# A change to a kernel

A Trainium2 kernel in raw Bass. Each change is traced through the code before it is run; then its result is given, and at the end why.

## The inputs

The reference program's inputs, by name, type and shape:

~~~text
x: float32 [16, 256, 256]
cond_1024: float32 [16, 256]
fside_BxS_0: float32 [16, 256]
mask_BxS_bk0: bool [16, 256]
L0_cond_ada_w: float32 [256, 1536]
L0_cond_ada_b: float32 [1536]
L0_cond_ssm_w1: float32 [256, 256]
L0_cond_ssm_b1: float32 [256]
L0_cond_ssm_w2: float32 [256, 256]
L0_cond_ssm_b2: float32 [256]
L0_cond_ff_w1: float32 [256, 512]
L0_cond_ff_b1: float32 [512]
L0_cond_ff_w2: float32 [512, 256]
L0_cond_ff_b2: float32 [256]
L1_cond_W_mod: float32 [256, 1536]
L1_cond_b_mod: float32 [1536]
L1_cond_W_qkv: float32 [256, 3072]
L1_cond_W_out: float32 [1024, 256]
L1_cond_b_out: float32 [256]
L1_cond_W1: float32 [256, 1024]
L1_cond_b1: float32 [1024]
L1_cond_W2: float32 [1024, 256]
L1_cond_b2: float32 [256]
L2_cond_ada_w: float32 [256, 768]
L2_cond_ada_b: float32 [768]
L2_cond_ssm_w1: float32 [256, 256]
L2_cond_ssm_b1: float32 [256]
L2_cond_ssm_w2: float32 [256, 256]
L2_cond_ssm_b2: float32 [256]
L2_cond_bwd_w1: float32 [256, 256]
L2_cond_bwd_b1: float32 [256]
L2_cond_bwd_w2: float32 [256, 256]
L2_cond_bwd_b2: float32 [256]
L2_cond_ffada_w: float32 [256, 768]
L2_cond_ffada_b: float32 [768]
L2_cond_ff_w1: float32 [256, 512]
L2_cond_ff_b1: float32 [512]
L2_cond_ff_w2: float32 [512, 256]
L2_cond_ff_b2: float32 [256]
L3_cond_Wq: float32 [256, 256]
L3_cond_bq: float32 [256]
L3_cond_Wk: float32 [256, 256]
L3_cond_bk: float32 [256]
L3_cond_Wv: float32 [256, 256]
L3_cond_bv: float32 [256]
L3_cond_W1: float32 [256, 1024]
L3_cond_b1: float32 [1024]
L3_cond_W2: float32 [1024, 256]
L3_cond_b2: float32 [256]
L3_cond_Wc: float32 [512, 1536]
L3_cond_bc: float32 [1536]
L3_cond_ln1_g: float32 [256]
L3_cond_ln1_b: float32 [256]
L3_cond_ln2_g: float32 [256]
L3_cond_ln2_b: float32 [256]
~~~

## The kernel

This version passes the check below. Parts that the changes do not touch are left out, as marked.

~~~python
from contextlib import ExitStack
import concourse.bass as bass
from concourse import mybir
ALU = mybir.AluOpType
ACT = mybir.ActivationFunctionType
F32 = mybir.dt.float32
F32R = mybir.dt.float32r
I32 = mybir.dt.int32
U8 = mybir.dt.uint8
AX_X = mybir.AxisListType.X
P = 128
BATCH, SEQ, D = 16, 256, 256
TPB = SEQ // P
DC = D // P
ROWW = TPB * D
HEADS, DH = 16, 64
INNER = HEADS * DH
PAIRS = HEADS // 2
GB = 2
GROUPS = BATCH // GB
GW = GB * SEQ
NPH = 8
L1_ATTN, L2_SSM, L3_ATTN, L3_FF = 2, 4, 6, 7
HID = {0: 256, 1: 512, 3: 1024, 4: 512, 5: 512, 7: 1024}
ACTF = {0: ACT.Gelu, 1: ACT.Gelu_apprx_tanh, 3: ACT.Gelu, 4: ACT.Gelu, 5: ACT.Gelu_apprx_tanh, 7: ACT.Gelu}
EPS = [1e-6, 1e-6, 1e-5, 1e-5, 1e-6, 1e-6, 1e-5, 1e-5]
def bass_cond_blocks(nc, t, out):
    def two(w1, w2):
        return [(t[w1], "w1", 0, 0), (t[w2], "w2", 0, 0)]
    PARTS = {
# ... lines 31 to 42 left out
    SLICES = [1] + [GROUPS if p - 1 in HID else BATCH for p in range(1, NPH)]
    SLICE_BASE = [sum(SLICES[:p]) for p in range(NPH + 1)]
    LOAD_BASE = [sum(16 * len(PARTS[q]) * SLICES[q] for q in range(p)) for p in range(NPH + 1)]
    ADA = [("L0_cond_ada_w", "L0_cond_ada_b", 0), ("L1_cond_W_mod", "L1_cond_b_mod", 0),
           ("L2_cond_ada_w", "L2_cond_ada_b", 0), ("L2_cond_ffada_w", "L2_cond_ffada_b", 0),
           ("L3_cond_Wc", "L3_cond_bc", 1)]
    COND = [(0, 0, 1, 2, "L0_cond_ssm_b2"), (0, 3, 4, 5, "L0_cond_ff_b2"),
# ... lines 50 to 52 left out
    BIASES = {0: ["L0_cond_ssm_b1"], 1: ["L0_cond_ff_b1"], 3: ["L1_cond_b1"],
              4: ["L2_cond_ssm_b1", "L2_cond_bwd_b1"], 5: ["L2_cond_ff_b1"],
              6: ["L3_cond_bq", "L3_cond_bk"], 7: ["L3_cond_b1"]}
    VEC_SRC, BIAS_AT, LN_AT = [], {}, {}
    def vec_rows(src):
        at = sum(v.shape[0] // P for v in VEC_SRC)
        VEC_SRC.append(src)
        return at
# ... lines 61 to 65 left out
    NVEC = sum(v.shape[0] // P for v in VEC_SRC)
    NC = BATCH * DC
    def before(per):
        return [sum(per(q) for q in range(p)) for p in range(NPH + 1)]
    CHUNK_BASE = before(lambda q: GROUPS * HID[q] // P if q in HID else 0)
    GROUP_BASE = before(lambda q: GROUPS if q in HID else 0)
    gate_scratch = nc.dram_tensor("gate_scratch", (NPH, BATCH, 2 * D), F32).ap()
    ctx = ExitStack()
    with ctx:
        def sb(name, shape, dt=F32, scope=ctx):
            return scope.enter_context(nc.sbuf_tensor(name, shape, dt))
        def sem(name):
            return ctx.enter_context(nc.semaphore(name))
# ... lines 79 to 103 left out
        HRING = 4
# ... lines 105 to 131 left out
        def weight_tile(name, words, front, others):
            scope = ExitStack()
            sb(f"{name}_front", [P, front], scope=scope)
            made = [sb(n, shape, scope=scope) for n, shape in others]
            scope.close()
            return sb(name, [P, words], F32R), made
# ... lines 138 to 147 left out
        WA, WB = [wahi, walo], [wbhi, wblo]
# ... lines 149 to 153 left out
        bank = [ctx.enter_context(nc.psum_tensor(f"bank{i}", [P, 512], F32)) for i in range(8)]
        T_BANKS = [bank[7], bank[6]]
        C_BANK = bank[6]
        def w_tiles(p):
            W = WA if p % 2 == 0 else WB
            n1 = DC * W1_COLS[p]
            v1 = [w[:, 0:n1].rearrange("p (k m) -> p k m", k=DC) for w in W]
            if not W2_CHUNKS[p]:
                return v1, None
            v2 = [w[:, n1:n1 + W2_CHUNKS[p] * D].rearrange("p (k m) -> p k m", m=D) for w in W]
            return v1, v2
        pro_loads = sem("pro_loads"); x_loaded = sem("x_loaded"); mask_rows = sem("mask_rows"); cond_tp = sem("cond_tp"); cond_cols = sem("cond_cols")
        consts = sem("consts"); ident_zero = sem("ident_zero"); silu_ready = sem("silu_ready"); x_rest = sem("x_rest")
        c_loaded = sem("c_loaded"); c_mm = sem("c_mm"); c_done = sem("c_done"); c_stored = sem("c_stored")
        c_step = sem("c_step"); ada_loaded = [sem(f"ada_loaded{m}") for m in range(len(ADA))]
        w_loaded = sem("w_loaded"); w_hi = sem("w_hi"); w_lo = sem("w_lo")
        phase_end = sem("phase_end")
        gate_loaded = [sem(f"gate_loaded{i}") for i in range(2 * GB)]
        ln_stats_s = sem("ln_stats"); ln_mv = sem("ln_mv"); ln_ve = sem("ln_ve"); ln_rstd = sem("ln_rstd")
        ln_xn = sem("ln_xn"); ln_tp = sem("ln_tp"); ln_nf = sem("ln_nf"); ln_lo = sem("ln_lo")
        u_mm = sem("u_mm"); h_act = sem("h_act"); h_lo = sem("h_lo")
# ... lines 175 to 187 left out
        ENGINES = 4
        def end_phase(eng, p, signs=True):
            if signs:
                eng.drain().then_inc(phase_end, 1)
            eng.wait_ge(phase_end, ENGINES * (p + 2))
        def xs(b):
            return x[:, bass.ds(b * ROWW, ROWW)]
        def split3(pe, dst, lhs, rhs, start, stop):
            pe.matmul(dst, lhs[1], rhs[0], start=start, stop=False, skip_group_check=True)
            pe.matmul(dst, lhs[0], rhs[1], start=False, stop=False, skip_group_check=True)
            return pe.matmul(dst, lhs[0], rhs[0], start=False, stop=stop, skip_group_check=True)
        def slice_views(p, s):
# ... lines 200 to 209 left out
            return views
        def weights_load(sp, p, s):
            if p < NPH:
                if p > 0:
                    sp.wait_ge(w_lo, SLICE_BASE[p] + s)
                for src, st, _, _ in slice_views(p, s):
                    sp.dma_start(st, src).then_inc(w_loaded, 16)
        def weights_hi(dve, p, s):
            if p < NPH:
                views = slice_views(p, s)
                dve.wait_ge(w_loaded, LOAD_BASE[p] + 16 * len(views) * (s + 1))
                dve.memset(spacer[:, 0:1], 0.0)
                for _, st, hi, _ in views:
                    last = dve.tensor_copy(hi, st)
                last.then_inc(w_hi, 1)
        def weights_lo(pool, p, s):
            if p < NPH:
                pool.wait_ge(w_hi, SLICE_BASE[p] + s + 1)
                for _, st, hi, lo in slice_views(p, s):
                    last = pool.tensor_tensor(lo, st, hi.bitcast(F32), ALU.subtract)
                last.then_inc(w_lo, 1)
        def sets(p):
            return 1 if p == L1_ATTN else GB
        def ln_stats(dve, p, b, j):
            u = p * BATCH + b
            for k in range(TPB):
                last = dve.bn_stats(stats[j][:, k, :], x[:, bass.ds(b * ROWW + k * D, D)])
            last.then_inc(ln_stats_s, 1)
            dve.wait_ge(ln_stats_s, u + 1)
            if not early(u, sets(p)):
                dve.wait_ge(ln_xn, u + 1 - sets(p))
            dve.memset(spacer[:, 1:2], 0.0)
            for k in range(TPB):
                last = dve.bn_aggr(meanvar[j][:, k, :], stats[j][:, k, :])
            last.then_inc(ln_mv, 1)
            dve.wait_ge(ln_mv, u + 1)
            dve.tensor_scalar(vareps[j][:, :], meanvar[j][:, :, 1], EPS[p], None, ALU.add).then_inc(ln_ve, 1)
        def ln_rsqrt(pool, p, b, j):
            pool.wait_ge(ln_ve, p * BATCH + b + 1)
            pool.tensor_tensor(rstd[j][:, :], vareps[j][:, :], mhalf[:, :], ALU.pow).then_inc(ln_rstd, 1)
        def ln_norm(dve, p, b, j):
            u = p * BATCH + b
            dve.wait_ge(ln_rstd, u + 1)
            if not early(u, sets(p)):
                dve.wait_ge(ln_tp, u + 1 - sets(p))
            for k in range(TPB):
                last = dve.tensor_scalar(xn[j][:, k * D:(k + 1) * D], x[:, bass.ds(b * ROWW + k * D, D)],
                                         meanvar[j][:, k, 0:1], rstd[j][:, k:k + 1], ALU.subtract, ALU.mult)
            last.then_inc(ln_xn, 1)
        def t_bank(p, j):
            if p == L1_ATTN:
                return bank[1]
            return T_BANKS[0] if p == 0 else T_BANKS[j]
        def ln_transpose(pe, p, b, j):
            u = p * BATCH + b
            pe.wait_ge(ln_xn, u + 1)
            pe.wait_ge(ln_nf, u if p == 0 else u + 1 - sets(p))
            T = t_bank(p, j)
            for c in range(DC):
                for k in range(TPB):
                    last = pe.transpose(T[:, c * SEQ + k * P:c * SEQ + (k + 1) * P],
                                        xn[j][:, k * D + c * P:k * D + (c + 1) * P], ident[:, :])
            last.then_inc(ln_tp, 1)
        def ln_modulate(act, p, b, j, hi):
            u = p * BATCH + b
            T = t_bank(p, j)
# ... lines 276 to 284 left out
        def ln_rest(dve, p, b, j, hi, lo):
            dve.wait_ge(ln_nf, p * BATCH + b + 1)
            dve.tensor_tensor(lo, nf[j][:, :].rearrange("p (c r) -> p c r", c=DC), hi.bitcast(F32),
                              ALU.subtract).then_inc(ln_lo, 1)
        def early(n, k):
            return isinstance(n, int) and n < k
        PHASES_OF = [[p for p in range(NPH) if COND[p][0] == m] for m in range(len(ADA))]
        STEPS = []
        for m in range(len(ADA)):
            STEPS += [("rows", m, at, min(512, widths[m] - at)) for at in range(0, widths[m], 512)]
            STEPS.append(("turn", m, 0, 0))
        TURN = [STEPS.index(("turn", m, 0, 0)) for m in range(len(ADA))]
        FIRST = TURN[0] + 1
        STORED = [sum(2 * len(PHASES_OF[q]) for q in range(m + 1)) for m in range(len(ADA))]
        C_LOADS = [sum(1 + len(PHASES_OF[q]) + (L2_SSM in PHASES_OF[q]) for q in range(m + 1))
                   for m in range(len(ADA))]
        def cond_step_tensor(pe, k):
            kind, m, at, w = STEPS[k]
# ... lines 303 to 324 left out
        def cond_step_vector(dve, k):
            def then(ins):
                c_steps[0] += 1
                ins.then_inc(c_step, 1)
                dve.wait_ge(c_step, c_steps[0])
# ... lines 330 to 342 left out
            for n, p in enumerate(PHASES_OF[m]):
                ga = crow[:, COND[p][3] * D:(COND[p][3] + 1) * D]
                own = b2row[:, n * D:(n + 1) * D]
                if p == L3_FF:
                    dve.tensor_copy(gbrow[:, n * D:(n + 1) * D], own)
                else:
# ... lines 349 to 363 left out
        def cond_loads(sp, m):
            if m:
                sp.wait_ge(c_done, TURN[m - 1] + 1)
            sp.dma_start(abrow[:, 0:widths[m]], t[ADA[m][1]].partition_broadcast(BATCH)).then_inc(c_loaded, 16)
            for n, p in enumerate(PHASES_OF[m]):
                sp.dma_start(b2row[:, n * D:(n + 1) * D], t[COND[p][4]].partition_broadcast(BATCH)).then_inc(c_loaded, 16)
                if p == L2_SSM:
                    sp.dma_start(bwdrow[:, :], t["L2_cond_bwd_b2"].partition_broadcast(BATCH)).then_inc(c_loaded, 16)
        def cond_store(sp, m):
            sp.wait_ge(c_done, TURN[m] + 1)
            for n, p in enumerate(PHASES_OF[m]):
                ga = COND[p][3]
                sp.dma_start(gate_scratch[p, :, 0:D], crow[:, ga * D:(ga + 1) * D]).then_inc(c_stored, 16)
                sp.dma_start(gate_scratch[p, :, D:2 * D], gbrow[:, n * D:(n + 1) * D]).then_inc(c_stored, 16)
        def cond_tensor(pe, slot):
            if FIRST + slot < len(STEPS):
                cond_step_tensor(pe, FIRST + slot)
        def cond_vector(dve, slot):
            if FIRST + slot < len(STEPS):
                cond_step_vector(dve, FIRST + slot)
        def cond_sync(sp, g):
            for m in range(1, len(ADA)):
                if (TURN[m] - FIRST) // 2 == g:
                    cond_store(sp, m)
                    if m + 1 < len(ADA):
                        cond_loads(sp, m + 1)
            if g == GROUPS - 1:
                sp.wait_ge(c_stored, 16 * STORED[-1])
        U_BANKS, Y_BANKS = bank[0:2], [bank[2:4], bank[4:6]]
        LOOK = 2
        def chunks(p):
            return HID[p] // P
        def ahead_of(p):
            return LOOK // chunks(p) + 1 if chunks(p) <= LOOK else 1
        def chunk_no(p, g, c):
            return CHUNK_BASE[p] + chunks(p) * g + c
        def ring(p, i, c):
            return (chunks(p) * i + c) % HRING
        def ff_hidden(pe, p, g, i, c):
            w1, _ = w_tiles(p)
            n = chunk_no(p, g, c)
            if c == 0:
                pe.wait_ge(ln_lo, p * BATCH + GB * g + GB)
            if not early(n, 2):
                pe.wait_ge(h_act, n - 1)
            for k in range(DC):
                last = split3(pe, U_BANKS[c % 2][:, :], [w[:, k, c * P:(c + 1) * P] for w in w1],
                              [m[:, k, :] for m in nT[i]], k == 0, k == DC - 1)
            last.then_inc(u_mm, 1)
        def ff_activate(act, p, g, i, c):
            n, r = chunk_no(p, g, c), ring(p, i, c)
            act.wait_ge(u_mm, n + 1)
            if not early(n, HRING):
                act.wait_ge(h_lo, n + 1 - HRING)
                act.wait_ge(w2_mm, n + 1 - HRING)
            at = BIAS_AT[p] + c
            for dst in (hf[r], hh[r]):
                last = act.activation(dst[:, :], U_BANKS[c % 2][:, :], ACTF[p], bias=vecs[:, at:at + 1])
            last.then_inc(h_act, 1)
        def ff_rest(dve, p, g, i, c):
            n, r = chunk_no(p, g, c), ring(p, i, c)
            dve.wait_ge(h_act, n + 1)
            dve.tensor_tensor(hl[r][:, :], hf[r][:, :], hh[r][:, :].bitcast(F32), ALU.subtract).then_inc(h_lo, 1)
        def ff_output(pe, p, g, i, c):
            _, w2 = w_tiles(p)
            n, r4 = chunk_no(p, g, c), ring(p, i, c)
            pe.wait_ge(h_lo, n + 1)
            if c == 0 and not early(GROUP_BASE[p] + g, 2):
                pe.wait_ge(y_taken, GB * (GROUP_BASE[p] + g - 1))
            for r in range(GB * TPB):
                last = split3(pe, Y_BANKS[i][r // TPB][:, (r % TPB) * D:(r % TPB + 1) * D],
                              [h[:, r * P:(r + 1) * P] for h in (hh[r4], hl[r4])],
                              [w[:, c, :] for w in w2], c == 0 and r % TPB == 0, c == chunks(p) - 1)
            last.then_inc(w2_mm, 1)
        def gate_row(i, j, half):
            return gates[:, GB * i + j, half * D:(half + 1) * D].unsqueeze(1).to_broadcast([P, TPB, D])
        def gate_count(p, g, i):
            return 8 * (GROUP_BASE[p] + g - i) + 16
        def rows_of(tile):
            return tile.rearrange("p (k d) -> p k d", k=TPB)
        def ff_take(dve, p, g, i):
            for j in range(GB):
                dve.wait_ge(w2_mm, chunk_no(p, g + 1, 0))
                dve.wait_ge(gate_loaded[GB * i + j], gate_count(p, g, i))
                if not early(GROUP_BASE[p] + g, 1):
                    dve.wait_ge(x_new, GB * (GROUP_BASE[p] + g))
                half = 1 if p == L3_FF else 0
                dve.tensor_tensor(rows_of(upd[:, j, :]), rows_of(Y_BANKS[i][j][:, :]), gate_row(i, j, half),
                                  ALU.add if half else ALU.mult).then_inc(y_taken, 1)
        def ff_add(dve, p, g, i):
            for j in range(GB):
                n = GB * (GROUP_BASE[p] + g) + j
                b = GB * g + j
                if p == L3_FF:
                    dve.wait_ge(gated2, n - GB * GROUP_BASE[L3_FF] + 1)
                    dve.tensor_tensor(xs(b), xs(b), act2[:, j, :], ALU.add).then_inc(x_new, 1)
                    continue
                dve.wait_ge(y_taken, n + 1)
                dve.wait_ge(xb_ready, n + 1)
                if p == L2_SSM:
                    dve.memset(spacer[:, 2 + j:3 + j], 0.0)
                    dve.tensor_copy(act2[:, j, :], xs(b))
                    dve.tensor_copy(mcur[:, j, :], maski[:, bass.ds(b * TPB, TPB)])
                    dve.tensor_tensor(upd[:, j, :], upd[:, j, :], xb[:, j, :], ALU.add).then_inc(x_tmp, 1)
                    dve.wait_ge(x_tmp, 2 * b + 1)
                    dve.memset(spacer[:, 4 + j:5 + j], 0.0)
                    for k in range(TPB):
                        last = dve.copy_predicated(act2[:, j, k * D:(k + 1) * D],
                                                   mcur[:, j, k:k + 1].to_broadcast([P, D]),
                                                   upd[:, j, k * D:(k + 1) * D])
                    last.then_inc(x_tmp, 1)
                    dve.wait_ge(x_tmp, 2 * b + 2)
                    dve.memset(spacer[:, 6 + j:7 + j], 0.0)
                    dve.tensor_copy(xs(b), act2[:, j, :]).then_inc(x_new, 1)
                else:
                    dve.tensor_tensor(xs(b), upd[:, j, :], xb[:, j, :], ALU.add).then_inc(x_new, 1)
        def ff_gelu2(act, p, g):
            for j in range(GB):
                act.wait_ge(y_taken, GB * (GROUP_BASE[p] + g) + j + 1)
                act.activation(act2[:, j, :], upd[:, j, :], ACT.Gelu).then_inc(gelu2, 1)
        def ff_gate2(pool, p, g, i):
            for j in range(GB):
                pool.wait_ge(gate_loaded[GB * i + j], gate_count(p, g, i))
                pool.wait_ge(gelu2, GB * g + j + 1)
                pool.tensor_tensor(rows_of(act2[:, j, :]), rows_of(act2[:, j, :]), gate_row(i, j, 0),
                                   ALU.mult).then_inc(gated2, 1)
        def nT_unit(i, j):
            return [m[:, :, j * SEQ:(j + 1) * SEQ] for m in nT[i]]
        def ln_unit(name, eng, p, g, i, j):
            b = GB * g + j
            hi, lo = nT_unit(i, j)
            if name == "tensor":
                ln_transpose(eng, p, b, j)
            if name == "scalar":
                if not early(g, 2):
                    eng.wait_ge(u_mm, chunk_no(p, g - 1, 0))
                ln_modulate(eng, p, b, j, [hi[:, c, :] for c in range(DC)])
            if name == "vector":
                ln_rest(eng, p, b, j, hi, lo)
        def ff_body(name):
            def body(eng, p, g, i, left):
                C, ah = chunks(p), ahead_of(p)
                in_prev = left < GROUPS - 1
                la = (i + ah) % 2
                units = [(g + ah, la, j) for j in range(GB)] if left >= ah else []
                norms = [(GB * (g + ah + 1) + j, j) for j in range(GB)] if left >= ah + 1 else []
                for c in range(C):
                    k = c + LOOK
                    nxt = (g + k // C, (i + k // C) % 2, k % C) if k // C <= left else None
                    if name == "tensor":
                        for u in (units if C > GB and c == 0 else units[c:c + 1] if C <= GB else []):
                            ln_unit(name, eng, p, *u)
                        if nxt:
                            ff_hidden(eng, p, *nxt)
                        if p == 0:
                            cond_tensor(eng, C * g + c)
                        ff_output(eng, p, g, i, c)
                    if name == "scalar":
                        if c < len(units):
                            ln_unit(name, eng, p, *units[c])
                        if nxt:
                            ff_activate(eng, p, *nxt)
                        if p == L3_FF and c == 1 and in_prev:
                            ff_gelu2(eng, p, g - 1)
                    if name == "vector":
                        if c == 0 and in_prev:
                            ff_take(eng, p, g - 1, 1 - i)
                        if c < len(units):
                            ln_unit(name, eng, p, *units[c])
                        if nxt:
                            ff_rest(eng, p, *nxt)
                        if c == min(C - 1, 3 if p == L3_FF else 1) and in_prev:
                            ff_add(eng, p, g - 1, 1 - i)
                        if p == 0:
                            cond_vector(eng, C * g + c)
                        if C > GB and 2 <= c < 4:
                            for b, j in norms:
                                (ln_stats if c == 2 else ln_norm)(eng, p, b, j)
                if C <= GB and name == "vector":
                    if p == 0 and g == 0:
                        eng.wait_ge(x_rest, 16)
                    for b, j in norms:
                        ln_stats(eng, p, b, j)
                    for b, j in norms:
                        ln_norm(eng, p, b, j)
                if name == "vector":
                    weights_hi(eng, p + 1, g)
                    if left == 0:
                        ff_take(eng, p, g, i)
                        ff_add(eng, p, g, i)
                if name == "scalar" and left == 0 and p == L3_FF:
                    ff_gelu2(eng, p, g)
                if name == "gpsimd":
                    if p == L3_FF:
                        if in_prev:
                            ff_gate2(eng, p, g - 1, 1 - i)
                    else:
                        for j in range(GB):
                            eng.wait_ge(gate_loaded[GB * i + j], gate_count(p, g, i))
                            if not early(GROUP_BASE[p] + g, 1):
                                eng.wait_ge(x_new, GB * (GROUP_BASE[p] + g))
                            eng.tensor_tensor(rows_of(xb[:, j, :]), rows_of(xs(GB * g + j)), gate_row(i, j, 1),
                                              ALU.add).then_inc(xb_ready, 1)
                    for b, j in norms:
                        ln_rsqrt(eng, p, b, j)
                    weights_lo(eng, p + 1, g)
                    if left == 0 and p == L3_FF:
                        ff_gate2(eng, p, g, i)
                if name == "sync":
                    for j in range(GB):
                        if not early(GROUP_BASE[p] + g, 2):
                            eng.wait_ge(x_new, GB * (GROUP_BASE[p] + g - 1))
                        if p == 0 and g == 0 and j == 0:
                            eng.wait_ge(c_stored, 16 * STORED[0])
                        eng.dma_start(gates[:, GB * i + j, :],
                                      gate_scratch[p, bass.ds(GB * g + j, 1), :].to_broadcast([P, 2 * D])
                                      ).then_inc(gate_loaded[GB * i + j], 16)
                    weights_load(eng, p + 1, g)
                    if p == 0:
                        cond_sync(eng, g)
                    if p == L3_FF:
                        if in_prev:
                            x_store(eng, p, g - 1)
                        if left == 0:
                            x_store(eng, p, g)
            return body
        def x_store(sp, p, g):
            for j in range(GB):
                b = GB * g + j
                sp.wait_ge(x_new, GB * (GROUP_BASE[p] + g) + j + 1)
                sp.dma_start(out[bass.ds(b, 1), :, :].rearrange("b (k p) d -> p (b k) d", p=P),
                             xs(b).rearrange("p (k d) -> p k d", k=TPB)).then_inc(x_stored, 16)
        def ff_start(name, eng, p):
            ah = ahead_of(p)
            for g in range(ah + 1):
                for j in range(GB):
                    if name == "vector":
                        if p == 0 and g > 0:
                            eng.wait_ge(x_rest, 16)
                        ln_stats(eng, p, GB * g + j, j)
                    if name == "gpsimd":
                        ln_rsqrt(eng, p, GB * g + j, j)
                if name == "vector":
                    for j in range(GB):
                        ln_norm(eng, p, GB * g + j, j)
                if g < ah:
                    for j in range(GB):
                        ln_unit(name, eng, p, g, g % 2, j)
                if g == 0:
                    for c in range(LOOK):
                        f = {"tensor": ff_hidden, "scalar": ff_activate, "vector": ff_rest}.get(name)
                        if f:
                            f(eng, p, 0, 0, c)
        def ff_phase(name, eng, p):
            body = ff_body(name)
            ff_start(name, eng, p)
            if p == 0:
                for g in range(GROUPS):
                    body(eng, p, g, g % 2, GROUPS - 1 - g)
                return
            for g in range(2):
                body(eng, p, g, g, GROUPS - 1 - g)
            with eng.Fori(1, GROUPS // 2 - 1) as pair:
                for i in range(2):
                    body(eng, p, 2 * pair + i, i, 2)
            for g in range(GROUPS - 2, GROUPS):
                body(eng, p, g, g % 2, GROUPS - 1 - g)
        PROJ, SB_, PTB, OB, YB = bank[0:2], bank[2:4], (bank[4], bank[7]), bank[5], bank[6]
        PROJ_AT = {1: ("qk", 3), 2: ("v", 1, 0), 3: ("qk", 4), 4: ("v", 1, 1), 5: ("qk", 5), 7: ("qk", 6), 9: ("qk", 7),
                   11: ("qk", 0), 12: ("v", 0, 0), 13: ("qk", 1), 14: ("v", 0, 1), 15: ("qk", 2)}
        PROJ_SLOTS = sorted(PROJ_AT)
        NPROJ = len(PROJ_AT)
        LN_SLOT = 10
        AHEAD = [s for s in PROJ_SLOTS if s > LN_SLOT]
        LAST_OWN = 9
        SCALE = float(DH) ** -0.5
        A = L1_ATTN
        def proj_tensor(pe, b, s):
            what = PROJ_AT[s]
            k = len(AHEAD) + NPROJ * b + PROJ_SLOTS.index(s)
            own = b + 1 if s > LN_SLOT else b
            ring = PROJ[PROJ_SLOTS.index(s) % 2]
            (w, _), cols = w_tiles(A), what[1]
            pe.wait_ge(ln_lo, A * BATCH + own + 1)
            if not (isinstance(k, int) and k < 2):
                pe.wait_ge(proj_ev, k - 1)
            if what[0] == "qk":
                for h in range(2):
                    for c in range(DC):
                        col = h * INNER + cols * P
                        last = split3(pe, ring[:, h * SEQ:(h + 1) * SEQ], [v[:, c, col:col + P] for v in w],
                                      [m[:, c, :] for m in aT], c == 0, c == DC - 1)
            else:
                _, half, tile = what
                col = 2 * INNER + half * 512
# ... lines 659 to 662 left out
        def item(b, s):
            what = PROJ_AT[s]
            own = b + 1 if s > LN_SLOT else b
            return PAIRS * own + what[1] if what[0] == "qk" else 2 * TPB * own + 2 * what[1] + what[2]
        def proj_scalar(act, b, s):
            what, n = PROJ_AT[s], item(b, s)
            k = len(AHEAD) + NPROJ * b + PROJ_SLOTS.index(s)
            act.wait_ge(proj_mm, k + 1)
            if what[0] == "qk":
# ... lines 672 to 679 left out
        def v_slice(what):
            return [m[:, what[2], what[1] * 512:(what[1] + 1) * 512] for m in vv]
        def proj_vector(dve, b, s):
            what, n = PROJ_AT[s], item(b, s)
            k = len(AHEAD) + NPROJ * b + PROJ_SLOTS.index(s)
            dve.wait_ge(proj_ev, k + 1)
            if what[0] == "qk":
# ... lines 687 to 702 left out
                def lo(dst, src, hi):
                    return pool.tensor_tensor(dst, src, hi.bitcast(F32), ALU.subtract)
# ... lines 705 to 724 left out
        def PAIRS_OF(H, h):
            return H // 2 if isinstance(H, int) else (H_B[0] * PAIRS + h // 2)
        H_B = [0]
# ... lines 728 to 755 left out
        def prob_scale1(act, H, i, dst, base):
            act.wait_ge(rinv_ready, base + H + 1)
            act.activation(dst[:, 1, :], dst[:, 1, :], ACT.Copy, scale=rinv[i][:, 1:2]).then_inc(prob_ready1, 1)
# ... lines 759 to 770 left out
        def pt_read(act, H, i, base):
            n = base + H
            act.wait_ge(pt_mm, n + 1)
            if not early(n, 2):
                act.wait_ge(pv_mm, n - 1)
            act.activation(pt[i][0][:, :], PTB[i][:, :], ACT.Copy).then_inc(pt_hi, 1)
        def pt_rest(dve, H, i, base):
            dve.wait_ge(pt_hi, base + H + 1)
            dve.tensor_tensor(pt[i][1][:, :], PTB[i][:, :], pt[i][0][:, :].bitcast(F32), ALU.subtract
                              ).then_inc(pt_lo, 1)
# ... lines 781 to 790 left out
        def o_read(act, H, h, pair):
            act.wait_ge(pv_mm, H + 1)
            if not early(pair, 2):
                act.wait_ge(o_lo, pair - 1)
            j, i = h % 2, h // 2 % 2
            act.activation(of[i][j * DH:(j + 1) * DH, :], OB[0:DH, j * SEQ:(j + 1) * SEQ],
                           ACT.Copy).then_inc(o_ev, 1)
        def o_split(dve, pair, i):
            dve.wait_ge(o_ev, 2 * pair + 2)
            if not early(pair, 2):
                dve.wait_ge(out_mm, pair - 1)
            dve.tensor_copy(oT[i][0][:, :], of[i][:, :]).then_inc(o_hi, 1)
        def o_rest(pool, pair, i):
            pool.wait_ge(o_hi, pair + 1)
            pool.tensor_tensor(oT[i][1][:, :], of[i][:, :], oT[i][0][:, :].bitcast(F32),
                               ALU.subtract).then_inc(o_lo, 1)
# ... lines 807 to 825 left out
        def res_gpsimd(pool, b, n):
            pool.wait_ge(agate_loaded, 16 * (n + 1))
            if not early(n, 1):
                pool.wait_ge(ax_new, n)
            row = agate[:, D:2 * D].unsqueeze(1).to_broadcast([P, TPB, D])
            pool.tensor_tensor(axb[:, :].rearrange("p (k d) -> p k d", k=TPB),
                               xs(b).rearrange("p (k d) -> p k d", k=TPB), row, ALU.add
                               ).then_inc(axb_ready, 1)
        def gate_load(sp, p, b, n):
            if not early(n, 1):
                sp.wait_ge(ax_new, n)
            sp.dma_start(agate[:, :], gate_scratch[p, bass.ds(b, 1), :].to_broadcast([P, 2 * D])
                         ).then_inc(agate_loaded, 16)
        aT_hi = [aT[0][:, c, :] for c in range(DC)]
        def mh_slots(b, first, last):
            for i in range(HEADS):
                def head(o):
                    h = i + o
                    if (h < 0 and first) or (h >= HEADS and last):
                        return None
                    return (HEADS * b + h, h % HEADS)
                yield i, head(2), head(0), head(-1), head(1)
        def mh_projected(name, eng, b, i, first, last):
            s = (i - 1) % HEADS
            if s in PROJ_AT and not (i == 0 and first) and not (last and i > LN_SLOT):
                f = {"scalar": proj_scalar, "vector": proj_vector, "gpsimd": proj_gpsimd}
                f[name](eng, b if i else b - 1, s)
        def mh_tensor(pe, b, first, last):
            for i, ahead, now, prev, _ in mh_slots(b, first, last):
                if i == LN_SLOT and not last:
                    pe.wait_ge(proj_ev, len(AHEAD) + NPROJ * b + PROJ_SLOTS.index(LAST_OWN))
                    ln_transpose(pe, A, b + 1, 0)
                if ahead:
                    H_B[0] = b + 1 if i + 2 >= HEADS else b
                    scores(pe, *ahead)
                prob_transpose(pe, now[0], prob[i % 2], i % 2, 0)
                if prev:
                    own = b if i else b - 1
                    head_values(pe, *prev, 2 * TPB * own + (2 if prev[1] < 8 else 4))
                if i in PROJ_AT and not (last and i > LN_SLOT):
                    proj_tensor(pe, b, i)
                if i % 2 == 0 and (i >= 4 or not first):
                    j = (i // 2 - 2) % PAIRS
                    own = b if i >= 4 else b - 1
                    out_project(pe, PAIRS * own + j, j, own)
            if last:
                head_values(pe, HEADS * b + 15, 15, 2 * TPB * b + 4)
                out_project(pe, PAIRS * b + 6, 6, b)
                out_project(pe, PAIRS * b + 7, 7, b)
        def mh_scalar(act, b, first, last):
            for i, ahead, now, prev, nxt in mh_slots(b, first, last):
                if nxt:
                    prob_scale1(act, nxt[0], (i + 1) % 2, prob[(i + 1) % 2], 0)
                mh_projected("scalar", act, b, i, first, last)
                if i == LN_SLOT and not last:
                    act.wait_ge(proj_mm, len(AHEAD) + NPROJ * b + PROJ_SLOTS.index(LAST_OWN) + 1)
                    ln_modulate(act, A, b + 1, 0, aT_hi)
                pt_read(act, now[0], i % 2, 0)
                if ahead:
                    score_exp(act, ahead[0], SB_[i % 2], i % 2, prob[i % 2], SCALE, 0)
                if prev:
                    own = b if i else b - 1
                    o_read(act, *prev, PAIRS * own + prev[1] // 2)
            if last:
                o_read(act, HEADS * b + 15, 15, PAIRS * b + 7)
        def mh_vector(dve, b, first, last):
            for i, ahead, now, prev, nxt in mh_slots(b, first, last):
                if nxt:
                    prob_scale(dve, nxt[0], (i + 1) % 2, prob[(i + 1) % 2], 0)
                if i % 2 and (i > 1 or not first):
                    o_split(dve, *mh_pair(b, i))
                if i == 6 and not last:
                    ln_norm(dve, A, b + 1, 0)
                if ahead:
                    score_max(dve, ahead[0], SB_[i % 2][:, :], i % 2, SCALE, 0)
                mh_projected("vector", dve, b, i, first, last)
                if i == LN_SLOT and not last:
                    ln_rest(dve, A, b + 1, 0, aT[0][:, :, :], aT[1][:, :, :])
                pt_rest(dve, now[0], i % 2, 0)
                if i == 4 and not last:
                    ln_stats(dve, A, b + 1, 0)
                if i == 3 and not first:
                    res_vector(dve, A, b - 1, YB, out_mm, PAIRS * b, b - 1)
                if i == 7:
                    weights_hi(dve, A + 1, b)
            if last:
                o_split(dve, PAIRS * b + 7, 1)
                res_vector(dve, A, b, YB, out_mm, PAIRS * b + PAIRS, b)
        def mh_pair(b, i):
            j = (i - 3) // 2
            return PAIRS * (b if j >= 0 else b - 1) + j % PAIRS, j % 2
        def mh_gpsimd(pool, b, first, last):
            for i, ahead, now, prev, nxt in mh_slots(b, first, last):
                if i % 2 and (i > 1 or not first):
                    o_rest(pool, *mh_pair(b, i))
                mh_projected("gpsimd", pool, b, i, first, last)
                if i == 5 and not last:
                    ln_rsqrt(pool, A, b + 1, 0)
                if i == 7:
                    weights_lo(pool, A + 1, b)
                if i == 9:
                    res_gpsimd(pool, b, b)
            if last:
                o_rest(pool, PAIRS * b + 7, 1)
        def mh_sync(sp, b, first, last):
            gate_load(sp, A, b, b)
            weights_load(sp, A + 1, b)
        def mh_start(name, eng):
            if name == "tensor":
                ln_transpose(eng, A, 0, 0)
            if name == "scalar":
                ln_modulate(eng, A, 0, 0, aT_hi)
            if name == "vector":
                eng.memset(qz[0][0][:, :].bitcast(F32), 0.0)
                eng.memset(qz[0][1][:, :].bitcast(F32), 0.0)
                eng.memset(qz[1][0][:, :].bitcast(F32), 0.0)
                eng.memset(qz[1][1][:, :].bitcast(F32), 0.0).then_inc(zeros, 1)
                eng.wait_ge(zeros, 1)
                ln_stats(eng, A, 0, 0)
                ln_norm(eng, A, 0, 0)
                ln_rest(eng, A, 0, 0, aT[0][:, :, :], aT[1][:, :, :])
            if name == "gpsimd":
                ln_rsqrt(eng, A, 0, 0)
            f = {"tensor": proj_tensor, "scalar": proj_scalar, "vector": proj_vector, "gpsimd": proj_gpsimd}
            for s in AHEAD:
                f[name](eng, -1, s)
            for h in range(2):
                if name == "tensor":
                    scores(eng, h, h)
                if name == "vector":
                    score_max(eng, h, SB_[h][:, :], h, SCALE, 0)
                if name == "scalar":
                    score_exp(eng, h, SB_[h], h, prob[h], SCALE, 0)
            if name == "vector":
                prob_scale(eng, 0, 0, prob[0], 0)
            if name == "scalar":
                prob_scale1(eng, 0, 0, prob[0], 0)
        def mh_phase(eng, body):
            body(eng, 0, True, False)
            with eng.Fori(1, BATCH - 1) as b:
                body(eng, b, False, False)
            body(eng, BATCH - 1, False, True)
        QB, KB, VB, S1, O1 = bank[0], bank[1], bank[2], bank[3], bank[5]
        S6 = L3_ATTN
        SCALE1 = float(D) ** -0.5
        H0 = HEADS * BATCH
        V0 = 2 * TPB * BATCH
        qk1, kk1 = qz
        vv1 = [[m[:, 0, i * ROWW:(i + 1) * ROWW] for m in vv] for i in range(2)]
        a1 = [[m[:, :, :] for m in aT],
              [m[:, 1, 0:ROWW].rearrange("p (c r) -> p c r", c=DC) for m in vv]]
        def sh_qk(pe, b, j, which):
            (w, _) = w_tiles(S6)
            pe.wait_ge(ln_lo, S6 * BATCH + b + 1)
            B, lo, s = ((QB, q_lo, b_q), (KB, k_lo, b_k))[which]
            if not early(b, 1):
                pe.wait_ge(lo, b)
            for m in range(DC):
                for c in range(DC):
                    col = which * D + m * P
                    last = split3(pe, B[:, m * SEQ:(m + 1) * SEQ], [v[:, c, col:col + P] for v in w],
                                  [a[:, c, :] for a in a1[j]], c == 0, c == DC - 1)
            last.then_inc(s, 1)
        def sh_v(pe, b, j):
            (w, _) = w_tiles(S6)
            pe.wait_ge(v_lo, V0 + b)
            for r in range(TPB):
                for c in range(DC):
                    last = split3(pe, VB[:, r * D:(r + 1) * D], [a[:, c, r * P:(r + 1) * P] for a in a1[j]],
                                  [v[:, c, 2 * D:3 * D] for v in w], c == 0, c == DC - 1)
            last.then_inc(b_v, 1)
        def sh_scores(pe, b):
            pe.wait_ge(q_lo, b + 1)
            pe.wait_ge(k_lo, b + 1)
            pe.wait_ge(exp_ready, H0 + b)
            for q in range(TPB):
                for c in range(DC):
                    last = split3(pe, S1[:, q * SEQ:(q + 1) * SEQ],
                                  [m[:, c * SEQ + q * P:c * SEQ + (q + 1) * P] for m in qk1],
                                  [m[:, c * SEQ:(c + 1) * SEQ] for m in kk1], c == 0, c == DC - 1)
            last.then_inc(s_mm, 1)
        def sh_values(pe, b, j):
            pe.wait_ge(pt_lo, H0 + b + 1)
            pe.wait_ge(v_lo, V0 + b + 1)
# ... lines 1010 to 1016 left out
        QK_OF = ((QB, qk1, b_q, q_hi, q_lo, 0), (KB, kk1, b_k, k_hi, k_lo, DC))
        def sh_qk_hi(act, b):
            for B, dst, mm, hi, _, at in QK_OF:
                act.wait_ge(mm, b + 1)
                act.wait_ge(s_mm, H0 + b)
                for m in range(DC):
                    n = BIAS_AT[S6] + at + m
                    l = act.activation(dst[0][:, m * SEQ:(m + 1) * SEQ], B[:, m * SEQ:(m + 1) * SEQ],
                                       ACT.Identity, bias=vecs[:, n:n + 1])
                l.then_inc(hi, 1)
        def sh_qk_lo(dve, b):
            for B, dst, _, hi, lo, at in QK_OF:
                dve.wait_ge(hi, b + 1)
                for m in range(DC):
                    n = BIAS_AT[S6] + at + m
                    cols = slice(m * SEQ, (m + 1) * SEQ)
                    l = dve.scalar_tensor_tensor(dst[1][:, cols], B[:, cols], vecs[:, n:n + 1],
                                                 dst[0][:, cols].bitcast(F32), ALU.add, ALU.subtract)
                l.then_inc(lo, 1)
        def sh_v_hi(act, b, j):
            act.wait_ge(b_v, b + 1)
            act.wait_ge(pv_mm, H0 + b - 1)
            act.activation(vv1[j][0], VB[:, :], ACT.Copy).then_inc(v_hi, 1)
        def sh_v_lo(dve, b, j):
            dve.wait_ge(v_hi, V0 + b + 1)
            dve.tensor_tensor(vv1[j][1], VB[:, :], vv1[j][0].bitcast(F32), ALU.subtract).then_inc(v_lo, 1)
        def sh_ln(name, eng, b, j):
            if name == "tensor":
                ln_transpose(eng, S6, b, j)
            if name == "scalar":
                if not early(b, 2):
                    eng.wait_ge(b_v, b - 1)
                ln_modulate(eng, S6, b, j, [a1[j][0][:, c, :] for c in range(DC)])
            if name == "vector":
                ln_rest(eng, S6, b, j, *a1[j])
        def sh_turn(name, eng, b, i, left):
            n = 1 - i
            first = isinstance(b, int) and b == 0
            if name == "tensor":
                if left >= 2:
                    sh_ln(name, eng, b + 2, i)
                if left >= 1:
                    sh_qk(eng, b + 1, n, 0)
                    sh_qk(eng, b + 1, n, 1)
                prob_transpose(eng, b, prob[0], 0, H0)
                if left >= 1:
                    sh_v(eng, b + 1, n)
                    sh_scores(eng, b + 1)
                sh_values(eng, b, i)
            if name == "scalar":
                prob_scale1(eng, b, 0, prob[0], H0)
                if left >= 1:
                    sh_qk_hi(eng, b + 1)
                pt_read(eng, b, 0, H0)
                if left >= 1:
                    sh_v_hi(eng, b + 1, n)
                if left >= 2:
                    sh_ln(name, eng, b + 2, i)
                if left >= 1:
                    score_exp(eng, b + 1, S1, 0, prob[0], SCALE1, H0)
            if name == "vector":
                if left >= 3:
                    ln_stats(eng, S6, b + 3, n)
                prob_scale(eng, b, 0, prob[0], H0)
                if not first:
                    res_vector(eng, S6, b - 1, O1, pv_mm, H0 + b, BATCH + b - 1)
                if left >= 3:
                    ln_norm(eng, S6, b + 3, n)
                weights_hi(eng, S6 + 1, b)
                if left >= 1:
                    sh_qk_lo(eng, b + 1)
                pt_rest(eng, b, 0, H0)
                if left >= 1:
                    sh_v_lo(eng, b + 1, n)
                    score_max(eng, b + 1, S1[:, :], 0, SCALE1, H0)
                if left >= 2:
                    sh_ln(name, eng, b + 2, i)
                if left == 0:
                    res_vector(eng, S6, b, O1, pv_mm, H0 + b + 1, BATCH + b)
            if name == "gpsimd":
                if left >= 3:
                    ln_rsqrt(eng, S6, b + 3, n)
                weights_lo(eng, S6 + 1, b)
                res_gpsimd(eng, b, BATCH + b)
            if name == "sync":
                gate_load(eng, S6, b, BATCH + b)
                weights_load(eng, S6 + 1, b)
        def sh_start(name, eng):
            for b in range(3):
                j = b % 2
                if name == "gpsimd":
                    ln_rsqrt(eng, S6, b, j)
                if name == "vector":
                    ln_stats(eng, S6, b, j)
                    ln_norm(eng, S6, b, j)
                if b < 2:
                    sh_ln(name, eng, b, j)
                if b == 0:
                    if name == "tensor":
                        sh_qk(eng, 0, 0, 0)
                        sh_qk(eng, 0, 0, 1)
                        sh_v(eng, 0, 0)
                    if name == "scalar":
                        sh_qk_hi(eng, 0)
                        sh_v_hi(eng, 0, 0)
                    if name == "vector":
                        sh_qk_lo(eng, 0)
                        sh_v_lo(eng, 0, 0)
            if name == "tensor":
                sh_scores(eng, 0)
            if name == "scalar":
                score_exp(eng, 0, S1, 0, prob[0], SCALE1, H0)
            if name == "vector":
                score_max(eng, 0, S1[:, :], 0, SCALE1, H0)
        def sh_phase(name, eng):
            if name != "sync":
                sh_start(name, eng)
            for b in range(2):
                sh_turn(name, eng, b, b, BATCH - 1 - b)
            with eng.Fori(1, BATCH // 2 - 2) as pair:
                for i in range(2):
                    sh_turn(name, eng, 2 * pair + i, i, 3)
            for b in range(BATCH - 4, BATCH):
                sh_turn(name, eng, b, b % 2, BATCH - 1 - b)
        block = ctx.enter_context(nc.Block())
        def program(eng, name, mh_body, signs=True):
            for p in range(NPH):
                if p == L1_ATTN:
                    if name != "sync":
                        mh_start(name, eng)
                    mh_phase(eng, mh_body)
                elif p == L3_ATTN:
                    sh_phase(name, eng)
                else:
                    ff_phase(name, eng, p)
                if p < NPH - 1:
                    end_phase(eng, p, signs)
        row_srcs = [(condrows[n * NC:(n + 1) * NC, :], t[name].rearrange("b (k p) -> (b k) p", p=P))
                    for n, name in enumerate(("cond_1024", "fside_BxS_0"))]
        row_srcs.append((mask8[2 * NC:3 * NC, :], t["mask_BxS_bk0"].rearrange("b (k p) -> (b k) p", p=P)))
        at = 0
        for v in VEC_SRC:
            k = v.shape[0] // P
            row_srcs.append((vecrows[at:at + k, :], v.rearrange("(c p) -> c p", p=P)))
            at += k
        @block.sync
        def _(sp):
            sp.dma_start(adaw[0][:, :, :], t[ADA[0][0]].rearrange("(k p) m -> p k m", p=P)).then_inc(ada_loaded[0], 16)
            rows = t["x"].rearrange("b (k p) d -> p (b k) d", p=P)
            xv = x[:, :].rearrange("p (n d) -> p n d", d=D)
            n = GB * TPB
            sp.dma_start(xv[:, 0:n, :], rows[:, 0:n, :]).then_inc(x_loaded, 16)
            weights_load(sp, 0, 0)
            cond_loads(sp, 0)
            sp.dma_start(xv[:, n:, :], rows[:, n:, :]).then_inc(x_rest, 16)
            for m in range(1, len(ADA)):
                sp.dma_start(adaw[m][:, :, :], t[ADA[m][0]].rearrange("(k p) m -> p k m", p=P)).then_inc(ada_loaded[m], 16)
            cond_store(sp, 0)
            cond_loads(sp, 1)
            end_phase(sp, -1, False)
            program(sp, "sync", mh_sync, signs=False)
            sp.wait_ge(x_stored, 16 * BATCH)
        @block.scalar
        def _(act):
            for dst, src in row_srcs:
                act.dma_start(dst, src).then_inc(pro_loads, 16)
            act.wait_ge(cond_cols, 1)
            act.activation(siluT[:, :, :], condT[:, 0, :, :], ACT.Silu).then_inc(silu_ready, 1)
            end_phase(act, -1)
            program(act, "scalar", mh_scalar)
        @block.tensor
        def _(pe):
            pe.wait_ge(pro_loads, 16 * len(row_srcs))
            pe.wait_ge(consts, 1)
            pe.wait_ge(mask_rows, 1)
# ... lines 1192 to 1198 left out
            program(pe, "tensor", mh_tensor)
        @block.vector
        def _(dve):
            dve.memset(mhalf[:, :], -0.5)
            dve.wait_ge(pro_loads, 16 * len(row_srcs))
            dve.tensor_copy(condrows[2 * NC:3 * NC, :], mask8[2 * NC:3 * NC, :]).then_inc(mask_rows, 1)
            dve.wait_ge(cond_tp, 1)
# ... lines 1206 to 1208 left out
            dve.wait_ge(cond_cols, 1)
            weights_hi(dve, 0, 0)
            for k in range(FIRST):
                cond_step_vector(dve, k)
            dve.wait_ge(x_loaded, 16)
            end_phase(dve, -1)
            program(dve, "vector", mh_vector)
        @block.gpsimd
        def _(pool):
# ... lines 1218 to 1224 left out
def kernel(**inputs):
# ... lines 1226 to 1231 left out
    for name, value in inputs.items():
        a = _np.ascontiguousarray(value)
        arrays[f"in_{name}"] = a
        aps[name] = nc.dram_tensor(f"in_{name}", a.shape, _mybir.dt.from_np(a.dtype), kind="ExternalInput").ap()
    out = nc.dram_tensor("out", (BATCH, SEQ, D), F32, kind="ExternalOutput").ap()
# ... lines 1237 to 1240 left out
~~~

## The check

Each version is built for the chip and then run in the instruction-level simulator with its race detector on. The run must end, and the outputs must be finite and agree with the reference within bounds. A version can fail by a data race, a semaphore race, a deadlock, NaN or inf, wrong values, a read of memory that it has not written, or a refusal by the build. The simulator fills memory that was never written with NaN and refuses most reads of bytes that still belong to an earlier tile. The race detector takes semaphore waits and drains, with what follows from them, as order. Queue order serves between TensorE's matmuls and transposes, except in the row-tile case below; on another engine it does not order a compute instruction's write after an earlier compute instruction's read, whatever the distance. It also counts as data races, when nothing orders them, two engines on one PSUM bank and 32-partition quadrant, reads included; two matmuls from different row tiles of one tiling mode into one bank and quadrant; and two Pool instructions in which different Q7 cores both read or both write the same 16 partitions, the cores being counted from each operand's start partition. A wait on an engine's compute instruction covers its earlier compute instructions. Most reads of SBUF or PSUM bytes last written under another tensor's name are refused, padding included.

## Change 1, to the kernel above

~~~diff
--- before.py
+++ after.py
@@ -511,49 +511,54 @@
                     k = c + LOOK
                     nxt = (g + k // C, (i + k // C) % 2, k % C) if k // C <= left else None
                     if name == "tensor":
-                        for u in (units if C > GB and c == 0 else units[c:c + 1] if C <= GB else []):
+                        for u in units if C > GB and c == 0 else []:
                             ln_unit(name, eng, p, *u)
                         if nxt:
                             ff_hidden(eng, p, *nxt)
+                        for u in units[c:c + 1] if C <= GB else []:
+                            ln_unit(name, eng, p, *u)
                         if p == 0:
                             cond_tensor(eng, C * g + c)
                         ff_output(eng, p, g, i, c)
                     if name == "scalar":
-                        if c < len(units):
+                        if c < len(units) and C > GB:
                             ln_unit(name, eng, p, *units[c])
                         if nxt:
                             ff_activate(eng, p, *nxt)
+                        if c < len(units) and C <= GB:
+                            ln_unit(name, eng, p, *units[c])
                         if p == L3_FF and c == 1 and in_prev:
                             ff_gelu2(eng, p, g - 1)
                     if name == "vector":
                         if c == 0 and in_prev:
                             ff_take(eng, p, g - 1, 1 - i)
-                        if c < len(units):
+                        if c < len(units) and C > GB:
                             ln_unit(name, eng, p, *units[c])
+                        stats_at = 1 if C > GB else 0
+                        if c == stats_at:
+                            for b, j in norms:
+                                ln_stats(eng, p, b, j)
                         if nxt:
                             ff_rest(eng, p, *nxt)
-                        if c == min(C - 1, 3 if p == L3_FF else 1) and in_prev:
+                        if c < len(units) and C <= GB:
+                            ln_unit(name, eng, p, *units[c])
+                        if c == stats_at + 1:
+                            for b, j in norms:
+                                ln_norm(eng, p, b, j)
+                            weights_hi(eng, p + 1, g)
+                        if c == min(C - 1, 3 if p == L3_FF else 2) and in_prev:
                             ff_add(eng, p, g - 1, 1 - i)
                         if p == 0:
                             cond_vector(eng, C * g + c)
-                        if C > GB and 2 <= c < 4:
-                            for b, j in norms:
-                                (ln_stats if c == 2 else ln_norm)(eng, p, b, j)
-                if C <= GB and name == "vector":
-                    if p == 0 and g == 0:
-                        eng.wait_ge(x_rest, 16)
-                    for b, j in norms:
-                        ln_stats(eng, p, b, j)
-                    for b, j in norms:
-                        ln_norm(eng, p, b, j)
                 if name == "vector":
-                    weights_hi(eng, p + 1, g)
                     if left == 0:
                         ff_take(eng, p, g, i)
                         ff_add(eng, p, g, i)
                 if name == "scalar" and left == 0 and p == L3_FF:
                     ff_gelu2(eng, p, g)
                 if name == "gpsimd":
+                    for b, j in norms:
+                        ln_rsqrt(eng, p, b, j)
                     if p == L3_FF:
                         if in_prev:
                             ff_gate2(eng, p, g - 1, 1 - i)
@@ -564,12 +569,11 @@
                                 eng.wait_ge(x_new, GB * (GROUP_BASE[p] + g))
                             eng.tensor_tensor(rows_of(xb[:, j, :]), rows_of(xs(GB * g + j)), gate_row(i, j, 1),
                                               ALU.add).then_inc(xb_ready, 1)
-                    for b, j in norms:
-                        ln_rsqrt(eng, p, b, j)
                     weights_lo(eng, p + 1, g)
                     if left == 0 and p == L3_FF:
                         ff_gate2(eng, p, g, i)
                 if name == "sync":
+                    weights_load(eng, p + 1, g)
                     for j in range(GB):
                         if not early(GROUP_BASE[p] + g, 2):
                             eng.wait_ge(x_new, GB * (GROUP_BASE[p] + g - 1))
@@ -578,7 +582,6 @@
                         eng.dma_start(gates[:, GB * i + j, :],
                                       gate_scratch[p, bass.ds(GB * g + j, 1), :].to_broadcast([P, 2 * D])
                                       ).then_inc(gate_loaded[GB * i + j], 16)
-                    weights_load(eng, p + 1, g)
                     if p == 0:
                         cond_sync(eng, g)
                     if p == L3_FF:
@@ -928,8 +931,8 @@
             if last:
                 o_rest(pool, PAIRS * b + 7, 1)
         def mh_sync(sp, b, first, last):
+            weights_load(sp, A + 1, b)
             gate_load(sp, A, b, b)
-            weights_load(sp, A + 1, b)
         def mh_start(name, eng):
             if name == "tensor":
                 ln_transpose(eng, A, 0, 0)
@@ -1099,8 +1102,8 @@
                 weights_lo(eng, S6 + 1, b)
                 res_gpsimd(eng, b, BATCH + b)
             if name == "sync":
+                weights_load(eng, S6 + 1, b)
                 gate_load(eng, S6, b, BATCH + b)
-                weights_load(eng, S6 + 1, b)
         def sh_start(name, eng):
             for b in range(3):
                 j = b % 2
~~~

### Trace

**Step 1, the hunks.**
- Tensor body: for C<=GB, transposes move behind `ff_hidden` (T bank 7, `ln_tp`, U banks 0-1).
- Scalar body: for C<=GB, `ln_modulate` moves behind `ff_activate` (`nf`, `nT`, `ln_nf`).
- Vector body: for C<=GB, `ln_rest` moves behind `ff_rest`. `ln_stats` goes to c=0 or 1, and `ln_norm` and `weights_hi` to c=1 or 2. `ff_add` goes to min(C-1, 2), or stays at 3 for L3_FF. The `x_rest` wait in the body goes.
- Pool body: `ln_rsqrt` moves ahead of `xb` and `ff_gate2`.
- Sync body, `mh_sync`, `sh_turn`: `weights_load` moves ahead of the gate loads.

**Step 2, which phases take which branch.** HID/128 gives C=2 (p=0), 4 (p=1,4,5), 8 (p=3,7). Only p=0 has C<=GB=2. There `ahead_of` is 2//2+1=2; elsewhere it is 1. Slot `stats_at+1` is 1 for p=0 and 2 elsewhere, always below C. So `weights_hi` still runs exactly once per body, and `w_hi` reaches the same counts. `ff_add` lands at c=1 for p=0 (unchanged), c=2 for C=4 and p=3, c=3 for p=7.

**Step 3, removed `x_rest` wait.** Could group 3 be read before its DMA landed? For p=0, `ff_start` runs g=0,1,2 and contains `if p == 0 and g > 0: eng.wait_ge(x_rest, 16)` on Vector. That precedes every body on the same engine. Pool first reads group 1 rows after `x_new>=2`, a Vector increment after that wait. Group 0 rows lie under `x_loaded`, waited before the phase barrier. The removed wait is redundant.

**Step 4, p=0, body g=0.** Units are group 2 (b=4,5), la=0; norms are group 3 (b=6,7).
- Vector c=0: `ln_stats` u=6 waits `ln_xn>=5`, u=7 waits 6; `ff_start` normed b=0..5. Met.
- Tensor c=0: hidden chunk n=2 waits `ln_lo>=4` (groups 0,1 from the start) and `h_act>=1`. Then transpose u=4 waits `ln_nf>=4`. Met.
- Scalar c=0: activates n=2, then modulates b=4 after `u_mm>=chunk_no(0,1,0)=2`, which means both readers of nT[0] for group 0 are finished. Vector then does `ff_rest` n=2 and `ln_rest` b=4.
- Tensor c=1: hidden n=3 waits `h_act>=2`; transpose u=5 waits `ln_nf>=5`, given by scalar c=0.
- Vector c=1: `ff_rest`, `ln_rest` b=5, then `ln_norm` u=6 waits `ln_rstd>=7` and `ln_tp>=5`; u=7 waits 8 and 6. Transposes 4 and 5 are both ahead of anything needing these norms.

All three engines moved their unit work behind the chunk work together, so no crossing arises.

**Step 5, Pool order.** Can `ln_norm`, now ahead of `ff_add`, wait on a Pool stuck at `x_new`? Pool body g starts with `ln_rsqrt`, needing `ln_ve` from Vector's stats slot one c earlier. Only then comes `xb`, needing `x_new>=GB*(base+g)`, which `ff_add(g-1)` gives in Vector body g after the norms. `ff_add(g-1)` needs `xb_ready` from Pool body g-1, which needs `x_new` only through group g-2, given in Vector body g-1. With the old Pool order this would cycle; the moved lines break it. For p=7, gate2(g-1) follows the rsqrt and `ff_add` sits at c=3, so the chain is stats c=1, rsqrt, norm c=2, gate2, add.

**Step 6, middle trip with C=4 (p=1, g=3).** Units are group 4, norms group 5. Local numbers: `ln_norm` j=0 is b=10 and waits for transposes through b=8, done at tensor c=0. Stats b=10 waits for norm of b=8, done in body 2. At c=2 `ff_rest` needs hidden chunk n=16, which waits both `ln_lo` of group 4; Vector gave them at c=0 and c=1 before its stats. Scalar's n=16 activation needs `w2_mm>=13`, tensor's output at c=0; that needs `y_taken` through group 1 only. At the last trip norms are empty, `weights_hi` still runs, and take/add for g follow add(g-1).

**Step 7, reuse hazards in the LN buffers.** Does earlier stats overwrite live data? `stats[j]` was last read by `bn_aggr`, whose `ln_mv` Vector waited on. `meanvar[j]` is rewritten only after `ln_xn>=u-1`, which covers norm u-2. `vareps[j]` was read by Pool, and norm u-2 had waited `ln_rstd`. Pool's new `rstd[j]` write follows `ln_ve`, itself after that `ln_xn` wait. `xn[j]` waits `ln_tp`. These are semaphore orders, so DVE queue order is not leaned on.

**Step 8, later `ff_add`.** `upd` and `xb` live longer within the body, but `ff_take` and Pool's `xb` both wait `x_new`. For SSM, `act2` and `mcur` are rewritten after the next group's `ff_take`, which waited the previous `x_new`; the `x_tmp` values 2b+1 and 2b+2 keep their order.

**Step 9, Sync order in feed-forward.** `weights_load(p+1,g)` waits for Pool's `weights_lo(g-1)`, in Pool body g-1. That needs gates of g-1 (issued in Sync body g-1) and `weights_hi` of body g-1. No gate of g is needed. In p=0, `cond_sync(g-1)` waits `c_done` from slots 2g-2, 2g-1, both in Vector body g-1. `weights_hi` g, now before `cond_vector(2g+1)`, needs only the load at the head of Sync body g. No cycle. A full `w_loaded` count still covers each slice, and staging is reused after `w_lo`.

**Step 10, the first load and aliasing.** `weights_load(1,0)` formerly followed the `c_stored` wait. Could it hit `crow` or `gbrow` being stored? `slice_views` and the tile lines are left out. However, `crow` and `gbrow` stay in use for m=1..4 all through phase 0, beside slices 0-7, so sharing bytes would already corrupt data. `gates` still waits for `c_stored`.

**Step 11, attention.** In mh, Sync b waits `w_lo` of b-1 (Pool i=7 of body b-1), then gate b waits `ax_new>=b`, from Vector body b at i=3; Pool needs that gate at i=9. In sh, `res_vector(b-1)` precedes `weights_hi(b)`, and its `axb` comes from Pool turn b-1. That needs gate b-1, issued before Sync's turn b. Both close, including b=0 and b=15.

**Step 12, weighing.** Operands and space are unchanged. The riskiest new access is Vector's `ln_norm` before `ff_add`, closed by Pool's `ln_rsqrt` now first in its body. The left-out cond, modulate and `slice_views` lines leave a small residue. The forecast is a pass.

Verdict before the run: it passes the check (chance of passing: 91 in 100).

### Result

The version passed the check.

## Why change 1 passed

A near version deadlocked:

~~~text
DeadlockException: Deadlock detected!
simulate(): machine quiescent with 6 timeline(s) still parked — deadlock:
  Core 0: DVE waits for PL, PL waits for DVE.
  The program has branches, so an instruction said to be still to come may never run.
  Core 0: DVE is stuck at I-11937 (EventSemaphore, just before kernel.py:256): ln_rstd (Sem130) is 8 and must be >= 9. PL I-16921 (TensorTensor, kernel.py:249) would add 1, but comes 3 instructions after I-16916, where PL is stuck; 78 more instructions would add to it.
[cut]
~~~

From that version to this one:

~~~diff
--- before.py
+++ after.py
@@ -558,4 +558,6 @@
                     ff_gelu2(eng, p, g)
                 if name == "gpsimd":
+                    for b, j in norms:
+                        ln_rsqrt(eng, p, b, j)
                     if p == L3_FF:
                         if in_prev:
@@ -568,6 +570,4 @@
                             eng.tensor_tensor(rows_of(xb[:, j, :]), rows_of(xs(GB * g + j)), gate_row(i, j, 1),
                                               ALU.add).then_inc(xb_ready, 1)
-                    for b, j in norms:
-                        ln_rsqrt(eng, p, b, j)
                     weights_lo(eng, p + 1, g)
                     if left == 0 and p == L3_FF:
~~~

The risk is a circular wait between Vector and Pool. The change puts `ln_norm` (at `stats_at + 1`) ahead of `ff_add` in the Vector body, so `x_new` for the previous group is raised only after the norms. Pool's `xb` block waits for `eng.wait_ge(x_new, GB * (GROUP_BASE[p] + g))`. It must therefore not stand before the `ln_rsqrt` that those norms need. The lines that keep this right are the two `ln_rsqrt` lines at the head of the gpsimd branch.

The near version kept them after `xb`. Its message has DVE waiting for `ln_rstd` >= 9 with the value at 8. In `ln_norm` that is u=8, so p=0, b=8, and `norms` = `GB * (g + ah + 1)` with ah=2 gives body g=1. Body 0 got through because `early(0, 1)` drops Pool's `x_new` wait. In body 1 Pool is stuck before its pow `tensor_tensor`, likely at `x_new` >= 2, which comes from `ff_add` of group 0, behind the blocked norm.

In the kernel before the change, Pool had the same order, but Vector ran `ff_add` before the p=0 norms. In this version Pool's `ln_rsqrt` needs only `ln_ve`, raised by the earlier stats. The deciding rule, in-order waits on each engine, is in the code and the message.

The trace in hindsight. Step 5 decided it: it found that the old Pool order would cycle and named the moved lines as what breaks the cycle, which the near version's run confirms. Step 10 rests on left-out lines: `slice_views` and the tile placement are not printed, so its argument about `crow` and `gbrow` is partly a guess. The pass settles for the simulator that the earlier `weights_load` does no harm. Steps 4 and 9 also lean on the partly printed `ln_modulate` and the cond steps; the pass bears them out in the simulator. A chip run is not run.

To carry over. When work on one engine moves ahead of the instruction that raises a semaphore, check that the other engine issues what the moved work needs before its own wait on that semaphore, starting from the first trip where the `early` guard no longer drops the wait.
